# A change to a kernel

A Trainium2 kernel in raw Bass for eight cores. Each change is traced through the code before it is run; then its result is given, and at the end why.

## The inputs

From the reference program:

~~~python
kernel_name = 'mk_seq_preln_d1_jaxref_1024_9df861'
~~~

The reference program's inputs, by name, type and shape, before any split over the cores:

~~~text
L0_attn_x: float32 [4, 4096, 1024]
L0_attn_W_qkv: float32 [3072, 1024]
L0_attn_conv_w: float32 [3072, 1, 4]
L0_attn_W_z: float32 [1024, 1024]
L0_attn_W_b: float32 [16, 1024]
L0_attn_W_a: float32 [16, 1024]
L0_attn_dt_bias: float32 [16]
L0_attn_A_log: float32 [16]
L0_attn_W_out: float32 [1024, 1024]
L0_ffn_G1_R: float32 [1, 32, 4, 32]
L0_ffn_G2_R: float32 [4, 16, 1, 16]
L0_ffn_G1_I: float32 [1, 32, 4, 32]
L0_ffn_G2_I: float32 [4, 16, 1, 16]
L0_ffn_bias_real: float32 [512]
L0_ffn_bias_imag: float32 [512]
~~~

## The kernel

This version passes the check below. Parts that the changes do not touch are left out, as marked.

~~~python
import numpy as np
import contextlib
import concourse.bass as bass
import concourse.mybir as mybir
F32 = mybir.dt.float32
BF16 = mybir.dt.bfloat16
AF = mybir.ActivationFunctionType
ALU = mybir.AluOpType
H, HD, D, CDIM = 16, 64, 1024, 3072
TT = 512
SPLIT = 5
MASKNEG = -57344.0
NW, NB, NK, NR = 6, 6, 3, 4
def host_prep(inputs):
    f = lambda k: np.asarray(inputs[k], np.float32)
# ... lines 16 to 20 left out
    wall = np.concatenate([W_qkv, W_z], 0)
    wcat = np.ascontiguousarray(
        wall.reshape(32, 128, 8, 128).transpose(0, 3, 2, 1).reshape(32, 128, 1024))
    wout = np.ascontiguousarray(
        W_out.T.reshape(8, 128, 1024).transpose(1, 0, 2).reshape(128, 8192))
    wab = np.ascontiguousarray(
        np.concatenate([W_a, W_b], 0).reshape(32, 8, 128).transpose(2, 1, 0).reshape(128, 256))
    cw = np.ascontiguousarray(
        conv_w[:, 0, :].reshape(24, 128, 4).transpose(1, 0, 2).reshape(128, 96))
    p = np.arange(128)
    r = p % 32
    isa = (r < 16).astype(np.float32)
    hh = r % 16
    prow = np.zeros((128, 2), np.float32)
    prow[:, 0] = np.where(isa > 0, dtb[hh], 0.0)
    prow[:, 1] = np.where(isa > 0, alog[hh], 0.0)
    sel = np.zeros((128, 128), np.float32)
    mask32 = np.zeros((128, 32), np.float32)
    for q in range(128):
        if r[q] < 16:
# ... lines 41 to 46 stand in the diff
            bones32[par * 64:(par + 1) * 64, cc, 2 * cc + par] = 1.0
    bones = np.kron(np.eye(2, dtype=np.float32), np.ones((64, 64), np.float32))
    stc = np.zeros((73, 512), np.float32)
    stc[0:3] = 1.0
    stc[9:] = np.tile(np.repeat(np.eye(64, dtype=np.float32), 2, axis=1), (1, 4))
    mvc = np.zeros((73, 2, 512), np.float32)
    mvc[3:6, 0] = -1.0
    mvc[6:9, 1] = -1.0
    mvc[9:] = np.tile(np.where(np.arange(128)[None, :] < 2 * np.arange(64)[:, None],
                               np.float32(MASKNEG), np.float32(0.0)), (1, 4))[:, None, :]
    def g1cols(R, I):
        out = np.zeros((2, 4, 8, 2, 4, 2, 32), np.float32)
        for k, G in enumerate((R, I)):
            g = np.transpose(G[0], (1, 2, 0)).reshape(4, 4, 8, 32).transpose(0, 2, 1, 3)
            for h in range(2):
                out[k, :, :, h, :, h ^ k, :] = g
        return out.reshape(64, 512)
    def g2rows(R, I):
        return np.concatenate([np.repeat(np.transpose(G[:, :, 0, :], (0, 1, 2)).reshape(4, 256), 8, axis=0)
# ... lines 66 to 72 stand in the diff
        stc=stc, mvc=mvc.reshape(73, 1024),
        biasri=np.concatenate([br, bi]).reshape(1, 1024),
        g1=g1cols(f("L0_ffn_G1_R"), f("L0_ffn_G1_I")),
        g2=g2rows(f("L0_ffn_G2_R"), f("L0_ffn_G2_I")),
        gsel=np.tile(np.eye(8, dtype=np.float32), (8, 1)),
    )
    common = {k: np.ascontiguousarray(v, dtype=np.float32) for k, v in common.items()}
    in_maps = []
    for core in range(8):
        b, half = core // 2, core % 2
        m = dict(common)
        m["x"] = np.ascontiguousarray(x[b])
        m["half"] = np.array([[half]], np.int32)
# ... lines 86 to 88 left out
class Plan:
    def __init__(self, npre, nown):
# ... lines 91 to 93 left out
        for u in range(self.nt):
            self.uses += [(u, K_ + i) for i in range(8)]
            for i in range(8):
                self.uses += [(u, V_ + i), (u, Q_ + i), (u, Z_ + i)] if self.own(u) else [(u, V_ + i)]
# ... lines 98 to 130 left out
        self.bank = {}
    def own(self, u):
        return self.npre <= u < self.nt
    def o(self, u):
        return u - self.npre
# ... lines 136 to 147 left out
def build_program():
    nc = bass.Bass("TRN2", target_bir_lowering=False)
    es = contextlib.ExitStack()
    def din(name, shape):
        return nc.dram_tensor(name, list(shape), F32, kind="ExternalInput").ap()
    def dint(name, shape, dt):
        return nc.dram_tensor(name, list(shape), dt, kind="Internal").ap()
    d_x = din("x", [8 * TT, D])
    d_half = nc.dram_tensor("half", [1, 1], mybir.dt.int32, kind="ExternalInput").ap()
    d_w = din("wcat", [32, 128, 1024])
    d_wout = din("woutd", [128, 8192])
    d_wab = din("wab", [128, 256])
    d_cw = din("cw", [128, 96])
# ... lines 161 to 166 stand in the diff
    d_i128 = din("i128", [128, 128])
    d_stc = din("stc", [73, 512])
    d_mvc = din("mvc", [73, 1024])
    d_bias = din("biasri", [1, 1024])
    d_g1 = din("g1", [64, 512])
    d_g2 = din("g2", [64, 256])
    d_gsel = din("gsel", [64, 8])
    y = nc.dram_tensor("y", [SPLIT * TT, D], F32, kind="ExternalOutput").ap()
    wscr = dint("wscr", [32, 128, 1024], BF16)
    ascr = dint("ascr", [SPLIT, 2, 4, 32, 3, 128], BF16)
    escr = dint("escr", [SPLIT, 16, 4, 128], BF16)
    sb = lambda name, shape, dt=BF16: es.enter_context(nc.sbuf_tensor(name, shape, dt))[:]
# ... lines 179 to 201 left out
    S_f = sb("s_S", [128, 8, 64], F32)
    S_0 = sb("s_S0", [128, 8, 64])
    Sx = [sb(f"s_Sx{i}", [128, 3, 64], F32) for i in range(2)]
    Sb = [sb(f"s_Sb{i}", [128, 3, 64]) for i in range(2)]
# ... lines 206 to 211 left out
    gA = sb("s_gA", [128, 256], F32)
    gEK = gx[:, 0:128]
    gEA = sb("s_gEA", [128, 128])
    a3 = [sb(f"s_a3{i}", [128, 3, 128]) for i in range(2)]
    tmpA = sb("s_tmpA", [128, 128], F32)
    ekT = [sb(f"s_ekT{i}", [128, 64], F32) for i in range(2)]
    gam = [sb(f"s_gam{i}", [128, 32], F32) for i in range(2)]
    gcol = sb("s_gcol", [128, 1], F32)
    rhs32 = sb("s_rhs32", [128, 32], F32)
    bnA = sb("s_bnA", [128, 2, 16], F32)
    bnB = sb("s_bnB", [128, 4, 16], F32)
    wab = sb("s_wab", [128, 8, 32])
# ... lines 224 to 229 stand in the diff
    bones32 = sb("s_bones32", [128, 8, 32])
    i128f = sb("s_i128f", [128, 128], F32)
    i128b = sb("s_i128b", [128, 128])
    biasb = sb("s_biasb", [128, 1024])
    cst = sb("s_cst", [128, 4], F32)
    fg1, fg2, fsel = rr[0:64, 0:512], rr[0:64, 512:768], rr[0:64, 768:776]
    fl = [x2[2 + i][0:64, :].rearrange("p (e d g) -> p e d g", e=8, d=8) for i in range(2)]
    pRG = es.enter_context(nc.psum_tensor("pRG", [128, 2048], F32))[:]
    pR = [pRG[:, 512 * i:512 * i + 512] for i in range(4)]
    pG = es.enter_context(nc.psum_tensor("pG", [128, 512], F32))[:]
    pA = es.enter_context(nc.psum_tensor("pA", [128, 1024], F32))[:]
    pO = es.enter_context(nc.psum_tensor("pO", [128, 512], F32))[:]
    sems = {}
    def sem(name):
        if name not in sems:
            sems[name] = es.enter_context(nc.semaphore(name))
        return sems[name]
# ... lines 247 to 255 left out
    def tensor_program(p):
        pe = nc.tensor
        NPRE, NOWN, NT = p.npre, p.nown, p.nt
# ... lines 259 to 273 left out
        def first_turn(m):
# ... lines 275 to 278 left out
            for dc in range(8):
                ins = pe.transpose(out=pb[:, chunk(dc)], in_=lnx[m % 2][:, chunk(dc)], identity=i128b)
            ins.then_inc(sem("pe_first"), 1)
        def proj(u, cc):
            i = p.wpos[(u, cc)]
            pe.wait_ge(sem(p.wload[i][0]), p.wload[i][1])
            if p.own_halo(u, cc):
# ... lines 286 to 288 left out
                for dc in range(8):
                    ins = pe.matmul(ps[:, 0:4], wr[i % NW][:, chunk(dc)], lhalo[:, dc, :],
                                    start=(dc == 0), stop=(dc == 7))
                ins.then_inc(sem("pe_ownhalo"), 1)
# ... lines 293 to 296 left out
            for dc in range(8):
                ins = pe.matmul(ps, wr[i % NW][:, chunk(dc)], lnxT[u % 2][:, dc, :],
                                start=(dc == 0), stop=(dc == 7))
            ins.then_inc(sem("pe_proj"), 1)
        def conv(u, cc):
# ... lines 302 to 306 left out
            if i < 8 or u <= NPRE:
                pe.wait_ge(sem("v_diag"), p.diags.index(cc) + 1)
            ps = ring(("conv", u, cc), "a_silu", i + 1)
            for tap in range(4):
                ins = pe.matmul(ps, dg[:, cc, chunk(tap)], pre[:, i % NB, tap:tap + 512],
                                start=(tap == 0), stop=(tap == 3))
            ins.then_inc(sem("pe_conv"), 1)
        def ksum(u, j):
# ... lines 315 to 320 left out
            for c in range(4):
                ins = pe.matmul(pG[32 * c:32 * c + 32, 256:384], bones32[:, j, :],
                                ksq[k % NK][:, chunk(c)], start=(j == 0), stop=(j == 7),
                                tile_position=(0, 32 * c))
            ins.then_inc(sem("pe_ksum"), 1)
        def gates_ab(u):
# ... lines 327 to 331 left out
            else:
                pe.wait_ge(sem("v_gam"), u)
            for ab in range(2):
                for dc in range(8):
                    for c in range(4):
                        ins = pe.matmul(pG[32 * c:32 * c + 16, 128 * ab:128 * ab + 128],
                                        wab[:, dc, 16 * ab:16 * ab + 16], lnxT[u % 2][:, dc, chunk(c)],
                                        start=(dc == 0), stop=(dc == 7), tile_position=(0, 32 * c))
            ins.then_inc(sem("pe_gab"), 1)
        def gates_turn(u):
            pe.wait_ge(sem("a_ek"), u + 1)
            pe.wait_ge(sem("v_rhs"), u + 1)
# ... lines 344 to 346 left out
            pe.transpose(out=pG[:, 384:512], in_=gEK, identity=i128f)
            pe.matmul(pG[:, 0:32], sel, rhs32, start=True, stop=True).then_inc(sem("pe_gturn"), 1)
        def decay(u, i):
# ... lines 350 to 354 left out
            for c in range(4):
                ins = pe.matmul(pA[:, c * 256:(c + 1) * 256], st[k % 2][:, chunk(c)], m4[:, c],
                                start=(c % 2 == 0), stop=(c % 2 == 1))
            ins.then_inc(sem("pe_decay"), 1)
        def qk(u, i):
            k = 8 * p.o(u) + i
            pe.wait_ge(sem("a_silu"), p.silu(u, Q_ + i))
            both("v_p", k + 1)
            for c in range(4):
                for par in range(2):
                    rows = slice(par * 64, par * 64 + 64)
                    ins = pe.matmul(pA[:, par * 512 + c * 128:par * 512 + (c + 1) * 128],
# ... lines 367 to 384 stand in the diff
            ins.then_inc(sem("pe_state"), 1)
        def attend(u, i):
            k, a = 8 * p.o(u) + i, 8 * u + i
            pe.wait_ge(sem("v_p"), k + 1)
# ... lines 389 to 395 stand in the diff
                              vt[a % NR][:, c, par * 64:par * 64 + 64],
                              dsb[k % 2][:, par * 512 + c * 128:par * 512 + (c + 1) * 128],
                              start=(c == 0), stop=False, tile_position=(0, par * 64))
            for c in range(4):
                for par in range(2):
                    rows = slice(par * 64, par * 64 + 64)
                    s_in = S_0[rows, i, :] if c == 0 else Sb[k % 2][rows, c - 1, :]
                    ins = pe.matmul(pO[rows, chunk(c)], s_in, eb[rows, i, chunk(c)],
                                    start=False, stop=(c == 3),
                                    tile_position=(par * 64, par * 64))
            ins.then_inc(sem("pe_attend"), 1)
        def sums(u, k):
# ... lines 408 to 414 left out
            for e in range(2):
                pe.matmul(pA[:, e * 512:(e + 1) * 512], bones, osq[e], start=True, stop=False)
                ins = pe.matmul(pA[:, e * 512:(e + 1) * 512], bonesq, qsq[:, e, :],
                                start=False, stop=True)
            ins.then_inc(sem("pe_ss"), 1)
        def out_part(u, c, hf, ps, a, b):
            for cc in range(a, b):
                if c == 0 and hf == 0 and cc % 2 == 0:
                    pe.wait_ge(sem("v_gated"), 4 * p.o(u) + cc // 2 + 1)
                ins = pe.matmul(ps, og[:, cc, chunk(c)], wout[:, cc, hf * 512:(hf + 1) * 512],
                                start=(cc == 0), stop=(cc == 7))
            if b == 8:
                ins.then_inc(sem("pe_out"), 1)
# ... lines 428 to 440 left out
        def ffn(u, c):
# ... lines 442 to 446 left out
            for hf in range(2):
                ps = ring(("ffn", u, c, hf), "v_y", 2 * n + hf + 1)
                for dk in range(8):
                    ins = pe.matmul(ps, ln2T[n % 2][:, dk, :], wbig[:, dk, hf * 512:(hf + 1) * 512],
                                    start=(dk == 0), stop=(dk == 7))
                ins.then_inc(sem("pe_ffn"), 1)
        for m in range(4):
            first_turn(m)
        for u in range(NT):
            late = u - 1 if p.own(u - 1) else None
# ... lines 457 to 470 left out
            elif u > 0:
                state(u - 1, 5)
            conv(u, K_)
            proj(u, K_ + 2)
            if u == 0:
                unfold(4)
                unfold(5)
            conv(u, K_ + 1)
            if late is not None:
                qk(late, 6)
            elif u > 0:
                state(u - 1, 6)
            proj(u, K_ + 3)
# ... lines 484 to 489 stand in the diff
                state(late, 6)
                qk(late, 7)
            elif u > 0:
                state(u - 1, 7)
            proj(u, K_ + 4)
            if u == 0:
                unfold(8)
                unfold(9)
            conv(u, K_ + 3)
            ksum(u, 1)
# ... lines 500 to 518 left out
            if u == 0:
                unfold(14)
                unfold(15)
            conv(u, K_ + 6)
            ksum(u, 4)
            conv(u, K_ + 7)
            ksum(u, 5)
            if late is not None:
                sums(late, 3)
            if not p.own(u):
                proj(u, V_)
                ksum(u, 6)
                proj(u, V_ + 1)
                ksum(u, 7)
                conv(u, V_)
                proj(u, V_ + 2)
                conv(u, V_ + 1)
                gates_turn(u)
                for i in range(3, 8):
                    proj(u, V_ + i)
                    conv(u, V_ + i - 1)
                    state(u, i - 3)
                conv(u, V_ + 7)
                continue
            for k in range(4):
                a, b = 2 * k, 2 * k + 1
                if k >= 2:
                    sums(u, k - 2)
# ... lines 547 to 588 left out
        u = NT - 1
# ... lines 590 to 612 left out
    def scalar_program(p):
        act = nc.scalar
        NPRE, NOWN, NT = p.npre, p.nown, p.nt
        def rstd(bn, done, val):
            act.activation(out=bn[:, :, 14:15], in_=bn[:, :, 13:14], func=AF.Ln,
                           bias=EPS5).then_inc(sem(done), 1)
            act.wait_ge(sem(done), val + 1)
            act.activation(out=bn[:, :, 15:16], in_=bn[:, :, 14:15], func=AF.Exp,
                           scale=-0.5).then_inc(sem(done), 1)
        def ln1_rstd(m):
            if m >= 4 * NT:
# ... lines 624 to 638 left out
        def first_copy(m):
            act.wait_ge(sem("pe_first"), m + 1)
            act.copy(out=lnxT[0][:, :, chunk(m)],
                     in_=pR[p.bank[("first", m)]].bitcast(BF16).rearrange("p (a b) -> p a b", a=8)
                     ).then_inc(sem("a_first"), 1)
        def pre_copy(u, cc):
# ... lines 645 to 651 left out
            act.copy(out=pre[:, i % NB, 3:515], in_=pR[p.bank[(u, cc)]]).then_inc(sem("a_pre"), 1)
        def silu_k(u, j):
            i, k = p.dpos[(u, K_ + j)], 8 * u + j
            act.wait_ge(sem("pe_conv"), i + 1)
            if u > 0:
                act.wait_ge(sem(f"kturn{(k - 8) % NR}"), 16 * ((k - 8) // NR + 1))
                if p.own(u - 1):
# ... lines 659 to 682 left out
        def silu_z(u, j):
            k = 8 * p.o(u) + j
            act.wait_ge(sem("pe_proj"), p.wpos[(u, Z_ + j)] + 1)
            if k >= NR:
                act.wait_ge(sem("v_og"), k - NR + 1)
            act.activation(out=zp[k % NR], in_=pR[p.bank[(u, Z_ + j)]],
                           func=AF.Silu).then_inc(sem("a_z"), 1)
        def unfold(e):
            act.wait_ge(sem("pe_unfold"), e + 1)
            act.copy(out=wbig.rearrange("p r (f e) -> p e r f", e=16)[:, e],
                     in_=pR[p.bank[("unfold", e)]].rearrange("p (r f) -> p r f", r=8)
                     ).then_inc(sem("a_unfold"), 1)
        def gates_ab(u):
            act.wait_ge(sem("pe_gab"), u + 1)
            if u == 0:
                act.wait_ge(sem("c_prow"), 16)
            else:
                act.wait_ge(sem("pe_gturn"), u)
            act.activation(out=gx[:, 0:128], in_=pG[:, 0:128], func=AF.Exp, bias=prow[:, 0:1])
            act.activation(out=gx[:, 128:256], in_=pG[:, 128:256], func=AF.Exp,
                           scale=-1.0).then_inc(sem("a_gab"), 1)
            act.wait_ge(sem("a_gab"), u + 1)
            act.activation(out=gx, in_=gx, func=AF.Ln, bias=ONE).then_inc(sem("a_gln"), 1)
        def gates_last(u):
# ... lines 707 to 713 stand in the diff
                        act.wait_ge(sem(f"ekeep{c}"), 16 * p.o(u))
                act.activation(out=gEA, in_=gA[:, 0:128], func=AF.Exp).then_inc(sem("a_ea"), 1)
        def gates_k(u):
            act.wait_ge(sem("pe_ksum"), 8 * u + 8)
            act.wait_ge(sem("v_cum"), u + 1)
            act.activation(out=gx[:, 0:128], in_=pG[:, 256:384], func=AF.Ln,
# ... lines 720 to 726 stand in the diff
            if k >= 2:
                act.wait_ge(sem("pe_attend"), k - 1)
            act.activation(out=dsb[k % 2].rearrange("p (r c t) -> p c r t", r=2, c=4),
                           in_=pA.rearrange("p (c r t) -> p c r t", c=4, r=2),
                           func=AF.Exp).then_inc(sem("a_dexp"), 1)
        def square(u, i):
            k = 8 * p.o(u) + i
            act.wait_ge(sem("pe_attend"), k + 1)
            if k >= 2:
                act.wait_ge(sem("pe_ss"), k // 2)
            act.activation(out=osq[k % 2], in_=pO, func=AF.Square).then_inc(sem("a_osq"), 1)
# ... lines 738 to 744 left out
        def norms(u, k):
# ... lines 746 to 751 left out
            act.activation(out=rr, in_=pA, func=AF.Ln, scale=1.0 / 64,
                           bias=EPS11).then_inc(sem("a_r"), 1)
            act.wait_ge(sem("a_r"), 2 * g + 1)
            act.activation(out=rr, in_=rr, func=AF.Exp, scale=-0.5).then_inc(sem("a_r"), 1)
# ... lines 756 to 762 left out
        first_copy(2)
        first_copy(3)
        act.wait_ge(sem("c_prow"), 16)
        act.activation(out=prow[:, 3:4], in_=prow[:, 1:2], func=AF.Exp).then_inc(sem("a_coef"), 1)
        for u in range(NT):
            late = u - 1 if p.own(u - 1) else None
            m = 4 * (u + 1)
            gates_ab(u)
            if late is not None:
                norms(late, 2)
# ... lines 773 to 779 stand in the diff
            if u == 0:
                unfold(3)
            silu_k(u, 0)
            if u == 0:
                unfold(5)
            silu_k(u, 1)
            pre_copy(u, K_ + 3)
            if u == 0:
                unfold(7)
            silu_k(u, 2)
# ... lines 790 to 800 left out
            silu_k(u, 5)
            if late is not None:
                square(late, 7)
            pre_copy(u, K_ + 7)
            if u == 0:
                unfold(15)
            silu_k(u, 6)
            silu_k(u, 7)
            if late is not None:
                norms(late, 3)
# ... lines 811 to 816 stand in the diff
                pre_copy(u, V_ + 3)
                silu_v(u, 2)
                silu_v(u, 3)
                pre_copy(u, V_ + 5)
                silu_v(u, 4)
                ln1_rstd(m + 2)
                silu_v(u, 5)
                pre_copy(u, V_ + 7)
                silu_v(u, 6)
                silu_v(u, 7)
# ... lines 827 to 855 left out
        u = NT - 1
# ... lines 857 to 865 left out
    def vector_program(p):
        dve = nc.vector
        NPRE, NOWN, NT = p.npre, p.nown, p.nt
        built = [0]
        def ln1_stats(m):
            if m >= 4 * NT:
# ... lines 872 to 880 left out
        def ln1_norm(m):
            if m >= 4 * NT:
# ... lines 883 to 887 left out
            dve.tensor_scalar(out=lnx[m % 2], in0=xbuf(m), scalar1=bn[:, 12:13],
                              scalar2=bn[:, 15:16], op0=ALU.subtract,
                              op1=ALU.mult).then_inc(sem("v_norm"), 1)
        def diag(n):
            while built[0] < min(n, len(p.diags)):
# ... lines 893 to 896 left out
                dve.tensor_tensor(out=dg[:, cc, :].rearrange("p (a b) -> p a b", a=4),
                                  in0=i128f[:, None, :].broadcast_to([128, 4, 128]),
                                  in1=cw[:, cc, :, None].broadcast_to([128, 4, 128]),
                                  op=ALU.mult).then_inc(sem("v_diag"), 1)
# ... lines 901 to 947 left out
        def factors():
# ... lines 949 to 951 left out
            dve.tensor_scalar(out=g4, in0=g4, scalar1=-1.0, scalar2=None,
                              op0=ALU.mult).then_inc(sem("v_factor"), 1)
            for i in range(2):
                dve.tensor_tensor(
                    out=fl[i],
                    in0=fg2[:, i * 128:(i + 1) * 128].rearrange("p (e g) -> p e g", e=8)[:, :, None, :]
                    .broadcast_to([64, 8, 8, 16]),
                    in1=fsel[:, None, :, None].broadcast_to([64, 8, 8, 16]),
                    op=ALU.mult).then_inc(sem("v_factor"), 1)
# ... lines 961 to 964 left out
                            ).then_inc(sem("v_unfold"), 1)
        def split3(src, dst, done, val):
            dve.tensor_copy(out=dst[:, 0, :], in_=src).then_inc(sem(done), 1)
            dve.wait_ge(sem(done), val + 1)
            dve.tensor_tensor(out=tmpA, in0=src, in1=dst[:, 0, :],
                              op=ALU.subtract).then_inc(sem(done), 1)
            dve.wait_ge(sem(done), val + 2)
            dve.tensor_copy(out=dst[:, 1, :], in_=tmpA).then_inc(sem(done), 1)
            dve.wait_ge(sem(done), val + 3)
            dve.tensor_tensor(out=tmpA, in0=tmpA, in1=dst[:, 1, :],
# ... lines 975 to 980 stand in the diff
                dve.wait_ge(sem("v_coef"), 1)
            dve.tensor_scalar(out=gx[:, 0:128], in0=gx[:, 0:128], scalar1=prow[:, 2:3],
                              scalar2=None, op0=ALU.mult).then_inc(sem("v_g"), 1)
            dve.wait_ge(sem("v_g"), u + 1)
            if u > 0:
                dve.wait_ge(sem("a_ek"), u)
                dve.wait_ge(sem("v_at"), u)
# ... lines 988 to 1000 stand in the diff
                if o > 0:
                    dve.wait_ge(sem("akeep"), 16 * o)
                    dve.wait_ge(sem("v_tsplit"), 5 * o)
                split3(gA[:, 0:128], a3[0], "v_asplit", 5 * o)
        def gates_k(u):
            dve.wait_ge(sem("a_gk"), u + 1)
            dve.wait_ge(sem("v_cum"), u + 1)
            dve.scalar_tensor_tensor(out=gx[:, 0:128], in0=gx[:, 0:128], scalar=0.5, op0=ALU.mult,
                                     in1=gx[:, 128:256], op1=ALU.add).then_inc(sem("v_lnk"), 1)
            dve.wait_ge(sem("v_lnk"), u + 1)
            if p.o(u) > 0:
                dve.wait_ge(sem("v_tsplit"), 5 * p.o(u))
            dve.tensor_tensor(out=gA[:, 128:256], in0=gA[:, 0:128], in1=gx[:, 0:128],
                              op=ALU.add).then_inc(sem("v_at"), 1)
            if p.own(u):
                o = p.o(u)
                dve.wait_ge(sem("v_at"), u + 1)
                dve.wait_ge(sem("v_asplit"), 5 * o + 5)
                if o > 0:
                    dve.wait_ge(sem("tkeep"), 16 * o)
                split3(gA[:, 128:256], a3[1], "v_tsplit", 5 * o)
# ... lines 1022 to 1028 stand in the diff
        def kscale(u, i):
            a = 8 * u + i
            dve.wait_ge(sem(f"kturn{a % NR}"), 16 * (a // NR + 1))
            dve.wait_ge(sem("v_gam"), u + 1)
            k4 = kt[a % NR].rearrange("p c (r d) -> p c r d", r=2)
            e3 = ekT[u % 2].rearrange("p (c h) -> p c h", c=4)[:, :, 2 * i:2 * i + 2, None]
            dve.tensor_tensor(out=k4, in0=k4, in1=e3.broadcast_to([128, 4, 2, 64]),
                              op=ALU.mult).then_inc(sem("v_kt"), 1)
        def qtil(u, k):
            g = 4 * p.o(u) + k
            dve.wait_ge(sem("a_silu"), p.silu(u, Q_ + 2 * k + 1))
            for par in range(2):
                dve.wait_ge(sem(f"eb{par}{k // 2}"), 16 * (p.o(u) + 1))
            s = 2 * g % NR
            dve.tensor_tensor(out=eb[:, 2 * k:2 * k + 2, :], in0=qp[:, s:s + 2, :],
                              in1=eb[:, 2 * k:2 * k + 2, :], op=ALU.mult).then_inc(sem("v_qt"), 1)
        def scores(u, i):
            k = 8 * p.o(u) + i
            dve.wait_ge(sem("pe_qk"), k + 1)
            dve.wait_ge(sem("g_select"), k + 1)
# ... lines 1049 to 1077 stand in the diff
            dve.wait_ge(sem("a_z"), k + 1)
            if p.o(u) > 0:
                dve.wait_ge(sem("pe_out"), 8 * p.o(u))
                dve.wait_ge(sem("v_gated"), 4 * p.o(u) - 4 + i // 2 + 1)
            dve.tensor_tensor(out=og[:, i, :], in0=pO, in1=zp[k % NR],
                              op=ALU.mult).then_inc(sem("v_og"), 1)
        def gate_norm(u, k):
            g = 4 * p.o(u) + k
            dve.wait_ge(sem("a_r"), 2 * g + 2)
            dve.wait_ge(sem("v_og"), 2 * g + 2)
            o2 = og[:, 2 * k:2 * k + 2, :]
            dve.tensor_tensor(out=o2, in0=o2, in1=rr.rearrange("p (a b) -> p a b", a=2),
                              op=ALU.mult).then_inc(sem("v_gated"), 1)
        def add_out(u, c):
# ... lines 1092 to 1096 left out
            for hf in range(2):
                half = x2[c][:, hf * 512:(hf + 1) * 512]
                dve.wait_ge(sem("pe_out"), 2 * n + hf + 1)
                dve.tensor_tensor(out=half, in0=pR[p.bank[("out", u, c, hf)]], in1=half,
                                  op=ALU.add).then_inc(sem("v_x2"), 1)
                dve.wait_ge(sem("v_x2"), 2 * n + hf + 1)
                ins = dve.bn_stats(out=bn[:, 6 * hf:6 * hf + 6], in_=half)
            ins.then_inc(sem("v_stat2"), 1)
            dve.wait_ge(sem("v_stat2"), 2 * n + 1)
            dve.bn_aggr(out=bn[:, 12:14], in_=bn[:, 0:12]).then_inc(sem("v_stat2"), 1)
        def ln2_norm(u, c, alone=False):
# ... lines 1108 to 1112 left out
            dve.tensor_scalar(out=ln2[n % 2], in0=x2[c], scalar1=bn[:, 12:13],
                              scalar2=bn[:, 15:16], op0=ALU.subtract,
                              op1=ALU.mult).then_inc(sem("v_norm2"), 1)
        def add_bias(u, c):
# ... lines 1117 to 1120 left out
            dve.tensor_tensor(out=x2[c], in0=x2[c], in1=biasb, op=ALU.add).then_inc(sem("v_bias"), 1)
        def add_ffn(u, c):
            n = 4 * p.o(u) + c
            dve.wait_ge(sem("v_bias"), n + 1)
            for hf in range(2):
                half = x2[c][:, hf * 512:(hf + 1) * 512]
                dve.wait_ge(sem("pe_ffn"), 2 * n + hf + 1)
                dve.tensor_tensor(out=half, in0=pR[p.bank[("ffn", u, c, hf)]], in1=half,
                                  op=ALU.add).then_inc(sem("v_y"), 1)
        for val, col in ((1e-5, 0), (1.0, 1), (1e-6, 2), (6.4e-11, 3)):
            dve.memset(cst[:, col:col + 1], val)
        dve.memset(pG, 0.0)
        dve.memset(S_f, 0.0)
        dve.memset(S_0, 0.0)
# ... lines 1135 to 1146 left out
        dve.wait_ge(sem("a_coef"), 1)
        dve.tensor_scalar(out=prow[:, 2:3], in0=prow[:, 3:4], scalar1=-1.0, scalar2=None,
                          op0=ALU.mult).then_inc(sem("v_coef"), 1)
        for u in range(NT):
            late = u - 1 if p.own(u - 1) else None
            m = 4 * (u + 1)
            def kpair(j):
                pre_copy(u, K_ + j)
                diag(j + 4)
            halo_in(u, K_)
            kpair(0)
# ... lines 1158 to 1166 stand in the diff
                kscale(late, 7)
                qtil(late, 3)
            halo_in(u, K_ + 2)
            kpair(2)
            if u == 0:
                unfold(2)
                unfold(4)
# ... lines 1174 to 1187 stand in the diff
                unfold(8)
            halo_out(u, K_ + 2)
            if late is not None:
                gate_z(late, 6)
            halo_in(u, K_ + 6)
            if late is not None:
                chain(late, 7)
            kpair(6)
            if u == 0:
                unfold(10)
# ... lines 1198 to 1200 left out
            if late is not None:
                gate_z(late, 7)
            diag(10)
            ln1_stats(m)
            ln1_stats(m + 1)
            halo_out(u, K_ + 6)
            if not p.own(u):
                halo_in(u, V_)
                pre_copy(u, V_)
                ln1_norm(m)
# ... lines 1211 to 1216 stand in the diff
                diag(14)
                gates_out(u)
                kscale(u, 0)
                kscale(u, 1)
# ... lines 1221 to 1244 stand in the diff
                a, b = 2 * k, 2 * k + 1
                halo_in(u, V_ + a)
                pre_copy(u, V_ + a)
                own_halo(u, Q_ + a)
                diag(16 + 2 * k + 2 if NPRE else 8 + 4 * k + 5)
                if k == 0:
                    gates_k(u)
                    if late is not None:
                        gate_norm(late, 3)
                if k >= 2:
                    gate_norm(u, k - 2)
# ... lines 1256 to 1275 left out
                diag(16 + 2 * k + 3 if NPRE else 8 + 4 * k + 6)
                if k > 0:
                    chain(u, a - 2)
# ... lines 1279 to 1288 left out
                if k > 0:
                    chain(u, b - 2)
# ... lines 1291 to 1301 left out
        u = NT - 1
# ... lines 1303 to 1307 left out
        chain(u, 6)
        scores(u, 7)
        gate_z(u, 6)
        chain(u, 7)
# ... lines 1312 to 1329 left out
    def gpsimd_program(p):
        pool = nc.gpsimd
        NPRE, NOWN, NT = p.npre, p.nown, p.nt
        def const(name, out, in_):
            pool.dma_start(out=out, in_=in_).then_inc(sem(name), 16)
# ... lines 1335 to 1353 left out
        def eb_load(u, h):
# ... lines 1355 to 1357 left out
            if o > 0:
                pool.wait_ge(sem("pe_attend"), 8 * o - 4 + 4 * h)
            for par in range(2):
                src = escr[o].rearrange("h c t -> h (c t)")[8 * h + par:8 * h + 8:2, :]
                pool.dma_start(out=eb[par * 64:(par + 1) * 64, 4 * h:4 * h + 4, :],
                               in_=src[None, :, :].broadcast_to([64, 4, TT])
                               ).then_inc(sem(f"eb{par}{h}"), 16)
# ... lines 1365 to 1369 left out
        def exponents(u, i):
# ... lines 1371 to 1377 left out
            for par in range(2):
                pool.dma_start(out=mv[k % 2][0:3, par * 512:(par + 1) * 512]
                               .rearrange("s (c t) -> s c t", c=4),
                               in_=ascr[o, 0][:, 2 * i + par].rearrange("c s t -> s c t")
                               ).then_inc(sem(f"mv{k % 2}"), 16)
            pool.wait_ge(sem("tkeep"), 16 * (o + 1))
            pool.dma_start(out=st[k % 2][3:9, :].rearrange("q (c t) -> q c t", c=4),
                           in_=ascr[o, 1][:, 2 * i:2 * i + 2].rearrange("c h s t -> (h s) c t")
                           ).then_inc(sem(f"st{k % 2}"), 16)
        def select(u, i):
            k = 8 * p.o(u) + i
            d3 = dsb[k % 2].rearrange("p (a b) -> p a b", a=8)
            pool.wait_ge(sem("a_dexp"), k + 1)
            pool.affine_select(out=d3, in_=d3, pattern=[[0, 8], [1, 128]], compare_op=ALU.is_ge,
# ... lines 1392 to 1404 stand in the diff
        zero_reg = pool.to_reg(0.0)
        pool.wait_ge(sem("v_init"), 1)
        pool.wait_ge(sem("x2"), 16)
        for i in range(1, NW):
            w_load(-1, i)
        const("c_bones", bones, d_bones)
        const("c_bonesq", bonesq, d_bonesq)
        for u in range(NT):
            late = u - 1 if p.own(u - 1) else None
            w_load(u, K_)
            if u == 0:
                for e in range(2):
                    const(f"c_st{e}", st[e], d_stc)
                    const(f"c_mv{e}", mv[e], d_mvc)
            if u == NPRE and NPRE:
                m = 4 * u - 1
                pool.wait_ge(sem(p.turned(m)[0]), p.turned(m)[1])
                pool.tensor_copy(out=lhalo, in_=lnxT[(u - 1) % 2][:, :, 508:512]
                                 ).then_inc(sem("g_lhalo"), 1)
            if late is not None:
                select(late, 6)
                select(late, 7)
            if p.own(u):
# ... lines 1428 to 1440 stand in the diff
            if late is not None:
                state_copy(late, 6)
            w_load(u, K_ + 6)
            w_load(u, K_ + 7)
            if late is not None:
                state_copy(late, 7)
            if p.own(u):
                eb_load(u, 1)
            if u == max(NPRE - 1, 0):
                const("c_bias", biasb, d_bias.broadcast_to([128, 1024]))
# ... lines 1451 to 1458 stand in the diff
            for k in range(4):
                a, b = 2 * k, 2 * k + 1
                w_load(u, V_ + a)
                if k == 0:
                    t_keep(u)
                if k > 0:
                    select(u, a - 2)
                w_load(u, Q_ + a)
                if k > 0:
                    select(u, b - 2)
# ... lines 1469 to 1473 left out
                if k > 0:
                    state_copy(u, a - 2)
                w_load(u, Z_ + b)
                if k > 0:
                    state_copy(u, b - 2)
            if u == 0 and NPRE == 0:
                const("c_wout", wout.rearrange("p a b -> p (a b)"), d_wout)
        u = NT - 1
        select(u, 6)
        select(u, 7)
    def sync_program(p):
        sp = nc.sync
        NPRE, NOWN, NT = p.npre, p.nown, p.nt
        def const(name, out, in_):
            sp.dma_start(out=out, in_=in_).then_inc(sem(name), 16)
        def x_load(m):
            if m >= 4 * NT:
# ... lines 1491 to 1510 left out
        def x_turn(m):
            if m >= 4 * NT:
# ... lines 1513 to 1517 left out
            if NPRE and u == NPRE + 1:
# ... lines 1519 to 1522 left out
        def k_turn(u, i):
            a = 8 * u + i
            sp.wait_ge(sem("a_silu"), p.silu(u, K_ + i))
            if a >= NR:
                sp.wait_ge(sem("pe_state"), a - NR + 1)
            sp.dma_start_transpose(out=kt[a % NR], in_=kp[:, i, :]).then_inc(sem(f"kturn{a % NR}"), 16)
        def v_turn(u, i):
            a = 8 * u + i
            sp.wait_ge(sem("a_silu"), p.silu(u, V_ + i))
            if a >= NR:
                k = a - NR - 8 * NPRE
                if k >= 0:
                    sp.wait_ge(sem("pe_attend"), k + 1)
                else:
                    sp.wait_ge(sem("pe_state"), a - NR + 1)
            sp.dma_start_transpose(out=vt[a % NR], in_=vp[a % 2]).then_inc(sem(f"vturn{a % NR}"), 16)
        def xr_load(u, c):
# ... lines 1540 to 1542 left out
            elif c < 2:
# ... lines 1544 to 1552 left out
            sp.dma_start_transpose(out=ln2T[n % 2], in_=ln2[n % 2]).then_inc(sem(f"x2turn{n % 2}"), 16)
        def y_store(u, c):
            n = 4 * p.o(u) + c
            sp.wait_ge(sem("v_y"), 2 * n + 2)
            sp.dma_start(out=y[n * 128:(n + 1) * 128, :], in_=x2[c]).then_inc(sem(f"yout{c}"), 16)
        x_load(1)
        const("c_i128f", i128f, d_i128)
        const("c_cw", cw.rearrange("p a b -> p (a b)"), d_cw)
        x_load(2)
        const("c_prow", prow[:, 0:2], d_prow)
# ... lines 1563 to 1568 stand in the diff
        x_load(5)
        const("c_g1", fg1, d_g1)
        const("c_g2", fg2, d_g2)
        const("c_gsel", fsel, d_gsel)
        for u in range(NT):
            late = u - 1 if p.own(u - 1) else None
            m = 4 * (u + 1)
            weights(u, K_)
            if u > 0 and late is None:
                k_turn(u - 1, 7)
# ... lines 1579 to 1584 left out
            if not p.own(u):
# ... lines 1586 to 1630 left out
        u = NT - 1
# ... lines 1632 to 1661 left out
def kernel(**inputs):
# ... lines 1663 to 1665 left out
    out = np.empty((4, 4096, 1024), np.float32)
    cut = SPLIT * TT
    for core in range(8):
# ... lines 1669 to 1674 left out
~~~

## The check

Each version is built for the chip and then run in the instruction-level simulator with its race detector on. The run must end, and the outputs must be finite and agree with the reference within bounds. A version can fail by a data race, a semaphore race, a deadlock, NaN or inf, wrong values, a read of memory that it has not written, or a refusal by the build. The simulator fills memory that was never written with NaN and refuses most reads of bytes that still belong to an earlier tile.

## Change 1, to the kernel above

~~~diff
--- before.py
+++ after.py
@@ -41,6 +41,10 @@
             par = r[q] % 2
             sel[q, par * 64:(par + 1) * 64] = 1.0
             mask32[q, (q // 32) * 8 + r[q] // 2] = 1.0
+    sufm = np.zeros((128, 128), np.float32)
+    for q in range(128):
+        for c in range(q // 32 + 1):
+            sufm[q, 32 * c + r[q]] = 1.0
     bones32 = np.zeros((128, 8, 32), np.float32)
     for cc in range(8):
         for par in range(2):
@@ -66,7 +70,7 @@
                                for G in (R, I)], 0)
     common = dict(
         wcat=wcat, woutd=wout, wab=wab, cw=cw, prow=prow,
-        sel=sel, mask32=mask32,
+        sel=sel, mask32=mask32, sufm=sufm,
         bones=bones, bonesq=bones * 0.004096,
         bones32=bones32.reshape(128, 256),
         i128=np.eye(128, dtype=np.float32),
@@ -161,6 +165,7 @@
     d_prow = din("prow", [128, 2])
     d_sel = din("sel", [128, 128])
     d_mask32 = din("mask32", [128, 32])
+    d_sufm = din("sufm", [128, 128])
     d_bones = din("bones", [128, 128])
     d_bonesq = din("bonesq", [128, 128])
     d_bones32 = din("bones32", [128, 256])
@@ -224,6 +229,8 @@
     cw = sb("s_cw", [128, 24, 4], F32)
     prow = sb("s_prow", [128, 4], F32)
     sel = sb("s_sel", [128, 128], F32)
+    sufm = sb("s_sufm", [128, 128], F32)
+    gsuf = sb("s_gsuf", [128, 1], F32)
     mask32 = sb("s_mask32", [128, 32], F32)
     bones = sb("s_bones", [128, 128])
     bonesq = sb("s_bonesq", [128, 128])
@@ -367,18 +374,24 @@
                                     kp[rows, i, chunk(c)], qp[rows, k % NR, chunk(c)],
                                     start=True, stop=True, tile_position=(par * 64, 0))
             ins.then_inc(sem("pe_qk"), 1)
+        def suffix(u):
+            pe.wait_ge(sem("v_cum"), u + 1)
+            if u == 0:
+                pe.wait_ge(sem("c_sufm"), 16)
+            pe.matmul(pG[:, 32:33], sufm, gA[:, 127:128], start=True, stop=True
+                      ).then_inc(sem("pe_suffix"), 1)
         def state(u, i):
-            a = 8 * u + i
+            a, k = 8 * u + i, 8 * p.o(u) + i
             pe.wait_ge(sem(f"vturn{a % NR}"), 16 * (a // NR + 1))
             pe.wait_ge(sem("v_kt"), a + 1)
-            if a > 0:
-                if i > 0 and p.own(u) or i == 0 and p.own(u - 1):
-                    pe.wait_ge(sem("v_og"), a - 8 * NPRE)
-                else:
-                    pe.wait_ge(sem("v_chain"), 4 * a)
+            if k > 0:
+                pe.wait_ge(sem("v_og"), k)
+            elif i == 0 and u > 0:
+                pe.wait_ge(sem("v_tile"), 2 * u)
             for c in range(4):
+                col = c if p.own(u) else i
                 for par in range(2):
-                    ins = pe.matmul(pO[par * 64:par * 64 + 64, c * 64:(c + 1) * 64],
+                    ins = pe.matmul(pO[par * 64:par * 64 + 64, col * 64:(col + 1) * 64],
                                     kt[a % NR][:, c, par * 64:par * 64 + 64],
                                     vt[a % NR][:, c, par * 64:par * 64 + 64],
                                     start=(c == 0), stop=(c == 3), tile_position=(0, par * 64))
@@ -389,7 +402,7 @@
             pe.wait_ge(sem("v_qt"), k // 2 + 1)
             pe.wait_ge(sem("v_sb"), k + 1)
             if u > 0:
-                pe.wait_ge(sem("g_s0"), (8 if NPRE else 0) + k - 8 + 1)
+                pe.wait_ge(sem("g_s0"), max((1 if NPRE else 0) + k - 7, 1))
             for c in range(4):
                 for par in range(2):
                     pe.matmul(pO[par * 64:par * 64 + 64, chunk(c)],
@@ -484,6 +497,8 @@
             if u == 0:
                 unfold(6)
                 unfold(7)
+            if not p.own(u):
+                suffix(u)
             conv(u, K_ + 2)
             ksum(u, 0)
             if late is not None:
@@ -707,7 +722,14 @@
             act.wait_ge(sem("v_cum"), u + 1)
             if u > 0:
                 act.wait_ge(sem("v_rhs"), u)
-            act.activation(out=gcol, in_=gA[:, 127:128], func=AF.Exp).then_inc(sem("a_gcol"), 1)
+            if not p.own(u):
+                act.wait_ge(sem("pe_suffix"), u + 1)
+                if u > 0:
+                    act.wait_ge(sem("a_ek"), u)
+                act.copy(out=gsuf, in_=pG[:, 32:33]).then_inc(sem("a_suffix"), 1)
+                act.wait_ge(sem("a_suffix"), u + 1)
+            act.activation(out=gcol, in_=gA[:, 127:128] if p.own(u) else gsuf,
+                           func=AF.Exp).then_inc(sem("a_gcol"), 1)
             if p.own(u):
                 if p.o(u) > 0:
                     for c in range(4):
@@ -720,7 +742,7 @@
                            bias=EPS6).then_inc(sem("a_gk"), 1)
             act.wait_ge(sem("v_at"), u + 1)
             act.activation(out=gEK, in_=gA[:, 128:256], func=AF.Exp, scale=-1.0,
-                           bias=gA[:, 127:128]).then_inc(sem("a_ek"), 1)
+                           bias=gA[:, 127:128] if p.own(u) else gsuf).then_inc(sem("a_ek"), 1)
         def decay(u, i):
             k = 8 * p.o(u) + i
             act.wait_ge(sem("pe_decay"), k + 1)
@@ -773,7 +795,8 @@
                 decay(late, 6)
                 decay(late, 7)
                 q_squares(late, 3)
-            gates_last(u)
+            if p.own(u):
+                gates_last(u)
             if u == 0:
                 unfold(1)
             pre_copy(u, K_ + 1)
@@ -811,6 +834,7 @@
             if not p.own(u):
                 ln1_rstd(m)
                 pre_copy(u, V_ + 1)
+                gates_last(u)
                 gates_k(u)
                 silu_v(u, 0)
                 silu_v(u, 1)
@@ -975,6 +999,14 @@
                               op=ALU.subtract).then_inc(sem(done), 1)
             dve.wait_ge(sem(done), val + 4)
             dve.tensor_copy(out=dst[:, 2, :], in_=tmpA).then_inc(sem(done), 1)
+        def gates_rhs(u):
+            dve.wait_ge(sem("a_gcol"), u + 1)
+            if u == 0:
+                dve.wait_ge(sem("c_mask32"), 16)
+            else:
+                dve.wait_ge(sem("pe_gturn"), u)
+            dve.tensor_scalar(out=rhs32, in0=mask32, scalar1=gcol, scalar2=None,
+                              op0=ALU.mult).then_inc(sem("v_rhs"), 1)
         def gates_cum(u):
             dve.wait_ge(sem("a_gln"), u + 1)
             if u == 0:
@@ -988,13 +1020,6 @@
             dve.tensor_tensor_scan(out=gA[:, 0:128], data0=ONE.broadcast_to([128, 128]),
                                    data1=gx[:, 0:128], initial=0.0, op0=ALU.mult,
                                    op1=ALU.add).then_inc(sem("v_cum"), 1)
-            dve.wait_ge(sem("a_gcol"), u + 1)
-            if u == 0:
-                dve.wait_ge(sem("c_mask32"), 16)
-            else:
-                dve.wait_ge(sem("pe_gturn"), u)
-            dve.tensor_scalar(out=rhs32, in0=mask32, scalar1=gcol, scalar2=None,
-                              op0=ALU.mult).then_inc(sem("v_rhs"), 1)
             if p.own(u):
                 o = p.o(u)
                 dve.wait_ge(sem("v_cum"), u + 1)
@@ -1022,7 +1047,10 @@
         def gates_out(u):
             dve.wait_ge(sem("pe_gturn"), u + 1)
             if u >= 2:
-                dve.wait_ge(sem("v_chain"), 32 * (u - 1))
+                if p.own(u - 2):
+                    dve.wait_ge(sem("v_chain"), 32 * (p.o(u) - 1))
+                else:
+                    dve.wait_ge(sem("v_tile"), 2 * (u - 1))
             dve.tensor_copy(out=ekT[u % 2].rearrange("p (c h) -> p c h", c=4),
                             in_=pG[:, 384:512].rearrange("p (c r) -> p c r", c=4)[:, :, 0:16])
             dve.tensor_copy(out=gam[u % 2], in_=pG[:, 0:32]).then_inc(sem("v_gam"), 1)
@@ -1049,29 +1077,40 @@
             dve.tensor_tensor(out=dsb[k % 2], in0=pA, in1=dsb[k % 2],
                               op=ALU.mult).then_inc(sem("v_p"), 1)
         def chain(u, i):
-            a, k = 8 * u + i, 8 * p.o(u) + i
-            dve.wait_ge(sem("pe_state"), a + 1)
+            k = 8 * p.o(u) + i
+            dve.wait_ge(sem("pe_state"), 8 * u + i + 1)
             dve.wait_ge(sem("v_gam"), u + 1)
-            if a >= 8 and k >= 0:
-                dve.wait_ge(sem("g_s0"), (8 if NPRE else 0) + k - 7)
+            if u > 0:
+                dve.wait_ge(sem("g_s0"), max((1 if NPRE else 0) + k - 7, 1))
             if k >= 2:
                 dve.wait_ge(sem("v_sb"), k - 1)
-            if a > 0:
-                dve.wait_ge(sem("v_chain"), 4 * a)
+            if k > 0:
+                dve.wait_ge(sem("v_chain"), 4 * k)
+            elif NPRE:
+                dve.wait_ge(sem("v_tile"), 2 * NPRE)
             for c in range(4):
                 if c > 0:
-                    dve.wait_ge(sem("v_chain"), 4 * a + c)
+                    dve.wait_ge(sem("v_chain"), 4 * k + c)
                 dve.scalar_tensor_tensor(
-                    out=S_f[:, i, :] if c == 3 else Sx[a % 2][:, c, :],
-                    in0=S_f[:, i, :] if c == 0 else Sx[a % 2][:, c - 1, :],
+                    out=S_f[:, i, :] if c == 3 else Sx[k % 2][:, c, :],
+                    in0=S_f[:, i, :] if c == 0 else Sx[k % 2][:, c - 1, :],
                     scalar=gam[u % 2][:, 8 * c + i:8 * c + i + 1],
                     in1=pO[:, c * 64:(c + 1) * 64], op0=ALU.mult,
                     op1=ALU.add).then_inc(sem("v_chain"), 1)
-            if p.own(u):
-                dve.wait_ge(sem("v_chain"), 4 * a + 3)
-                if k >= 2:
-                    dve.wait_ge(sem("pe_attend"), k - 1)
-                dve.tensor_copy(out=Sb[k % 2], in_=Sx[a % 2]).then_inc(sem("v_sb"), 1)
+            dve.wait_ge(sem("v_chain"), 4 * k + 3)
+            if k >= 2:
+                dve.wait_ge(sem("pe_attend"), k - 1)
+            dve.tensor_copy(out=Sb[k % 2], in_=Sx[k % 2]).then_inc(sem("v_sb"), 1)
+        def chain_tile(u):
+            dve.wait_ge(sem("pe_state"), 8 * u + 8)
+            dve.wait_ge(sem("v_gam"), u + 1)
+            if u > 0:
+                dve.wait_ge(sem("v_tile"), 2 * u)
+            dve.tensor_tensor(out=S_f, in0=S_f, in1=gam[u % 2][:, 0:8, None].broadcast_to([128, 8, 64]),
+                              op=ALU.mult).then_inc(sem("v_tile"), 1)
+            dve.wait_ge(sem("v_tile"), 2 * u + 1)
+            dve.tensor_tensor(out=S_f, in0=pO.rearrange("p (a b) -> p a b", a=8), in1=S_f,
+                              op=ALU.add).then_inc(sem("v_tile"), 1)
         def gate_z(u, i):
             k = 8 * p.o(u) + i
             dve.wait_ge(sem("a_osq"), k + 1)
@@ -1158,9 +1197,10 @@
             if u == 0:
                 unfold(0)
             gates_cum(u)
+            if p.own(u):
+                gates_rhs(u)
             if u > 0 and not p.own(u - 1):
                 kscale(u - 1, 7)
-                chain(u - 1, 5)
             if late is not None:
                 gate_norm(late, 2)
                 kscale(late, 6)
@@ -1174,14 +1214,12 @@
             halo_out(u, K_)
             if late is not None:
                 scores(late, 6)
-            elif u > 0:
-                chain(u - 1, 6)
             halo_in(u, K_ + 4)
             if late is not None:
                 chain(late, 6)
                 scores(late, 7)
             elif u > 0:
-                chain(u - 1, 7)
+                chain_tile(u - 1)
             kpair(4)
             if u == 0:
                 unfold(6)
@@ -1211,6 +1249,7 @@
                 ln1_norm(m + 1)
                 diag(12)
                 halo_in(u, V_ + 2)
+                gates_rhs(u)
                 gates_k(u)
                 pre_copy(u, V_ + 2)
                 halo_out(u, V_)
@@ -1221,24 +1260,19 @@
                 halo_in(u, V_ + 4)
                 pre_copy(u, V_ + 4)
                 halo_out(u, V_ + 2)
-                chain(u, 0)
                 ln1_stats(m + 2)
                 ln1_stats(m + 3)
                 kscale(u, 2)
                 kscale(u, 3)
                 diag(16)
                 halo_in(u, V_ + 6)
-                chain(u, 1)
                 pre_copy(u, V_ + 6)
                 halo_out(u, V_ + 4)
                 kscale(u, 4)
-                chain(u, 2)
                 ln1_norm(m + 2)
                 ln1_norm(m + 3)
                 kscale(u, 5)
-                chain(u, 3)
                 kscale(u, 6)
-                chain(u, 4)
                 halo_out(u, V_ + 6)
                 continue
             for k in range(4):
@@ -1392,13 +1426,15 @@
                                fill=zero_reg, base=0, channel_multiplier=-1
                                ).then_inc(sem("g_select"), 1)
         def state_copy(u, i):
-            if u == NT - 1 or u < NPRE - 1:
+            if u == NT - 1:
                 return
-            a, k = 8 * u + i, 8 * p.o(u) + i
-            pool.wait_ge(sem("v_chain"), 4 * a + 4)
-            if k >= 0:
-                pool.wait_ge(sem("pe_attend"), k + 1)
+            k = 8 * p.o(u) + i
+            pool.wait_ge(sem("v_chain"), 4 * k + 4)
+            pool.wait_ge(sem("pe_attend"), k + 1)
             pool.tensor_copy(out=S_0[:, i, :], in_=S_f[:, i, :]).then_inc(sem("g_s0"), 1)
+        def state_first():
+            pool.wait_ge(sem("v_tile"), 2 * NPRE)
+            pool.tensor_copy(out=S_0, in_=S_f).then_inc(sem("g_s0"), 1)
         const("c_wab", wab.rearrange("p a b -> p (a b)"), d_wab)
         w_load(-1, 0)
         const("c_bones32", bones32.rearrange("p a b -> p (a b)"), d_bones32)
@@ -1428,13 +1464,10 @@
                 a_keep(u)
             w_load(u, K_ + 1)
             w_load(u, K_ + 2)
-            if u > 0 and late is None:
-                state_copy(u - 1, 5)
-                state_copy(u - 1, 6)
             w_load(u, K_ + 3)
             w_load(u, K_ + 4)
-            if u > 0 and late is None:
-                state_copy(u - 1, 7)
+            if u == NPRE > 0:
+                state_first()
             if p.own(u):
                 eb_load(u, 0)
             w_load(u, K_ + 5)
@@ -1451,8 +1484,6 @@
             if not p.own(u):
                 for i in range(8):
                     w_load(u, V_ + i)
-                    if i >= 3:
-                        state_copy(u, i - 3)
                 if u == NPRE - 1:
                     const("c_wout", wout.rearrange("p a b -> p (a b)"), d_wout)
                 continue
@@ -1563,6 +1594,8 @@
         x_load(3)
         const("c_sel", sel, d_sel)
         const("c_mask32", mask32, d_mask32)
+        if NPRE:
+            const("c_sufm", sufm, d_sufm)
         w_keep(0)
         w_keep(1)
         x_load(4)
~~~

### Trace

1. The hunks, in order:
 - Host: `sufm` [128,128] is built, added to `common`, declared as `d_sufm`. SBUF gains `sufm` (512 B per partition) and `gsuf` (4 B).
 - PE: new `suffix(u)` writes `pG[:, 32:33]` and increments `pe_suffix`. `state` has new waits and `col = c if p.own(u) else i` in `pO`. `attend` has a new `g_s0` threshold. `suffix` is called before `conv(u, K_ + 2)`.
 - ACT: `gates_last` copies `pG[:, 32:33]` to `gsuf` on non-own tiles, and there moves after `pre_copy(u, V_ + 1)`. The `gates_k` bias becomes `gsuf` on those tiles.
 - DVE: `gates_rhs` is split from `gates_cum`. `gates_out` and `chain` get new counts. `chain_tile` (`v_tile`) replaces eight `chain` calls per non-own tile.
 - Pool: `state_first` replaces the non-own `state_copy` calls.
 - SP: a `c_sufm` load if `NPRE`.

2. Host algebra. `sufm[q, 32*c + r[q]] = 1` for c ≤ q//32, so output row 32c+r sums `gA[q,127]` over chunks c..3 of the same r. For c=0 that is four chunks, for c=3 one. `gEK = exp(suffix - A - lnk/2...)` thus carries a key to the tile end. `mask32` and `sel` turn `exp(gsuf)` into `gam[:, 8c+i]`, and c=0 is the whole-tile decay, which is `gam[:, 0:8]`. The recurrence S·gam + Σ over chunks is the right one.

3. Who writes the new operands? `c_sufm` is loaded on SP and `suffix(0)` waits for 16. `suffix` runs only on a non-own tile, so NPRE > 0 and the load exists. Both operands are fp32 in SBUF, with output [128,1] in PSUM: the same kind of fp32 matmul as `sel, rhs32`. `gsuf` is written before its two uses, with `a_suffix >= u+1` between. The two new tensors hold 516 B per partition; the total cannot be formed from the printed allocations.

4. `state` on a non-own tile, i=0,3,7: it writes columns 0:64, 192:256 and 448:512 of `pO`. Does `start=(c == 0)` of i=3 damage i=0? The Trainium skill's PSUM page says that flag clears bits, not data, over the bank and the quadrants written. Group i=0 has already had its four c terms, so nothing is later added to it. Par 0 uses quadrants 0-1 and par 1 uses 2-3, so their bits are separate. On own tiles, c=1..3 find clear bits and overwrite, as intended.

5. `pO` reuse. `state(1,0)` waits `v_tile >= 2`, both halves of `chain_tile(0)`. `state(NPRE,0)` has k=0 and waits `2*NPRE`. Own k=1 waits `v_og >= 1`; own k=8 waits 8. For i>0 on a non-own tile no one reads `pO` until `pe_state >= 8u+8`. This closes.

6. Counts. `g_s0` becomes 1 at `state_first`, then 1+k+1 after copy k. `attend` at k=0 and k=7 waits 1; at k=8 it waits 2, which is copy 0; k=15 waits 9, copy 7. With NPRE=0, k=8 waits 1, copy 0. `chain` uses the same numbers before it overwrites `S_f`. `v_chain` now counts own k only: k=0 skips, k=1 waits 4, `state_copy` waits 4k+4. `gates_out(NPRE+1)` waits `v_tile >= 2*NPRE`; `gates_out(NPRE+2)` waits `v_chain >= 32`. All agree.

7. `chain_tile`. The second op has one PSUM input (`pO`) and one SBUF input, which is legal. The RAW on `S_f` is covered by `v_tile >= 2*u+1`. `S_0` is written whole by `state_first` after `v_tile >= 2*NPRE`, before `attend`.

8. Does the later `gates_rhs` deadlock? ACT order: `pre_copy(V_+1)`, `gates_last` (`a_gcol`), `gates_k`. DVE order: `ln1_norm(m+1)`, `halo_in(V_+2)`, `gates_rhs`, `gates_k`. `a_gcol` precedes ACT's wait on `v_at`, and DVE gives `v_at` after `gates_rhs`. PE's `gates_turn` comes later still. `suffix` needs `v_cum`, given by `gates_cum` early in the tile, and at u = 0 also `c_sufm`. `state_first` stands where the old pool wait for the last chain stood. No cycle is visible.

9. WAR on `gA` and `gsuf`. `gates_cum(u+1)` waits `a_ek >= u+1`, which follows ACT's wait on `pe_suffix`, so PE has read column 127. The next `gsuf` copy waits `a_ek >= u`. `gcol` is protected by `v_rhs >= u`. Closed.

10. `pG` content. Column 32 on rows 16..31 of each strip keeps a suffix value, which the next `gates_ab` on ACT reads. It is finite and not positive, so `exp` stays finite, and those rows are not selected by `mask32` or `[0:16]`. Harmless. `suffix` uses `start=True`, clearing bits over the whole `pG` bank; it comes after `gates_ab` (through `v_cum`) and before `ksum(u, 0)`, so no open group is cut. DVE's earlier `pG` reads finished before PE's `gates_ab(u)` by `v_gam >= u`.

11. `pG` as a bank: it is 512 fp32, one 2 KiB bank. The new reader is `act.copy(out=gsuf, in_=pG[:, 32:33])` over all four quadrants. What might PE write then? PE order after `suffix`: `ksum(u,0..5)`, `proj(u, V_)`, `ksum(u, 6)`, `proj(u, V_ + 1)`, `ksum(u, 7)`. ACT reaches the copy after `pre_copy(u, V_ + 1)`, which consumes `proj(u, V_ + 1)`; that orders `ksum(u, 6)` and earlier before it. `ksum(u, 7)` is issued after that projection and writes `pG[32c:32c+32, 256:384]`, the same bank and all four quadrants.

12. Does anything order `ksum(u, 7)` with the copy? `gates_last` waits for `v_cum >= u+1`, `v_rhs >= u`, `pe_suffix >= u+1` and `a_ek >= u`; none follows `ksum(u, 7)`. `pe_ksum >= 8u+8` is first waited on in ACT's `gates_k`, after the copy. In the other direction, `ksum(u, 7)` needs the squares of key 7, from before the copy in ACT's order. The wait lines of `ksum` and `pre_copy` are left out; but none of them waits for `a_suffix`, a semaphore the diff adds and waits for only in `gates_last`. Ring reuse (`NK` = 3, `NB` = 6) points to older items.

13. How bad is that? The skill's PSUM page says a TensorE write and a ScalarE read of one bank and quadrant collide even at different addresses, and that guarding must be by bank, not address. The old code met `pG` reads on ACT only after `pe_gab` or after `pe_ksum >= 8u+8`, with no PE write to `pG` open. In time, the 512-column `pre_copy` may let the four small matmuls finish first, so a checker that looks only at overlap or at bytes could miss it.

14. Weighing: algebra, counts, reuse and progress close. The one open place is the `gsuf` copy against `ksum(u, 7)` in bank `pG`, on each non-own tile. The forecast is a data race of the bank-conflict kind, with real doubt because bytes are disjoint and timing favours PE.

Verdict before the run: it fails with a data race (chance of passing: 42 in 100).

### Result

The version failed with a data race.

~~~text
PsumBankConflict: PSUM bank conflict (core 0): Activation READ(pG) and the earlier PE WRITE(pG) both use PSUM bank 4, partitions 0-31, and nothing orders them: the earlier instruction is PE instruction #254 and engine Activation is only synchronized with PE instructions through #253.
Prior Instruction I-12283 :  PE Matmult out=[dt.float32@pG_set+256:[[512, 32], [1, 128]]] in=[dt.bfloat16@s_ksq1_set:[[512, 128], [1, 128]], dt.bfloat16@s_bones32_set+224:[[256, 128], [1, 32]]] start_tensor_calc=False stop_tensor_calc=True tile_size=(128, 32) tile_position=(0, 0) 
Current Instruction I-18150 : ACT TensorCopy out=[dt.float32@s_gsuf_set:[[1, 128], [1, 1]]] in=[dt.float32@pG_set+32:[[512, 128], [1, 1]]]  update:S[a_suffix]++1
~~~

## Trying a fix

Steps 11 and 12 found this: ACT's copy of `pG[:, 32:33]` into `s_gsuf` meets PE #254, the matmul at `pG+256` reading `bones32+224` (j = 7), while ACT is synchronized through #253 only. The wait for `pe_ksum >= 8u+8` must precede the copy.

~~~diff
--- before.py
+++ after.py
@@ -725,4 +725,5 @@
             if not p.own(u):
                 act.wait_ge(sem("pe_suffix"), u + 1)
+                act.wait_ge(sem("pe_ksum"), 8 * u + 8)
                 if u > 0:
                     act.wait_ge(sem("a_ek"), u)
~~~

The wait puts all of `ksum(u, 7)` before the copy. PE's next `pG` write is in `gates_turn`, behind `a_ek >= u+1`, which ACT gives after the copy. `gates_k` already waited for this count directly after `gates_last`, and DVE's `gates_rhs` stands directly before its own `gates_k`, so a new cycle is unlikely. The remaining risk is a second fault in the new counts or in the left-out lines. Chance of passing: 88 in 100.

The patched version passed the check.

The pass confirms that waiting for `pe_ksum` orders the copy after every `ksum` of the tile and that no second fault stood behind it in the check; the patched version was not run on a chip. This cures the fault. The copy may not overlap `ksum(u, 7)` in any case; beyond that, the wait also holds back the `gcol` exponent and DVE's `gates_rhs`, which waits for `a_gcol`. Waiting just ahead of the non-own `gates_last(u)` call would order the same.

## Why change 1 failed

The deciding rule comes from the PSUM page of the Trainium skill and from the message: two engines' accesses to one bank and quadrant must be ordered, even at disjoint columns.

Before the change `gates_last` read only `gA`, in SBUF. ACT's reads of `pG` stood in `gates_ab`, behind `pe_gab`, and in `gates_k`, behind `pe_ksum >= 8u+8`.

By the PSUM page a chip is harmed too when the two accesses overlap: error 1004, and a colliding read mostly gets wrong data. How often the two would overlap on a chip was not measured.

The trace in hindsight. The forecast was right, and steps 11 and 12 decided it. Step 11 took the wait of `pre_copy` from left-out lines, and the message's "only synchronized with PE instructions through #253" agrees with it. Step 12's remark that `ksum(u, 7)` "needs the squares of key 7, from before the copy in ACT's order" also rests on left-out lines; the pass fits it, since ACT now waits for `ksum(u, 7)` before the copy and the run still ends. The result settles step 13's doubt: the checker asks for an order by bank and partitions (the message names bank 4, partitions 0-31), though the columns are disjoint. The simulator pass of the patched version supports, in the simulator only, the closings of steps 5 to 8 and both parts of step 10: the value left in column 32, and the order of `suffix` before `ksum(u, 0)`, which the patch leaves in place.

To carry over. When a change adds an access by one engine to a PSUM bank and quadrant that another engine also reads or writes, even at other columns, list the other engine's accesses there, before and after the instruction whose semaphore the new access waits for. Find what orders each of them with the new access. If that instruction is a compute instruction, those before it on its engine are covered by its completion; those after it need something else that orders them, in one direction or the other.
